# A change to a kernel

A Trainium2 kernel in raw Bass. Each change is traced through the code before it is run; then its result is given, and at the end why.

## The inputs

From the reference program:

~~~python
kernel_name = 'mk_audio_tower_d1_tok_audfeat256_r4_b0be01'
~~~

The reference program's inputs, by name, type and shape:

~~~text
x: float32 [8, 750, 64]
L0_tok_W_in: float32 [2, 64, 64]
L0_tok_b_in: float32 [2, 64]
L0_tok_W_out: float32 [2, 64, 64]
L0_tok_b_out: float32 [2, 64]
L0_tok_core_diag: float32 [64]
L0_tok_conv_filter: float32 [15]
L0_attn_Wq: float32 [64, 64]
L0_attn_Wk: float32 [64, 64]
L0_attn_Wv: float32 [64, 64]
L0_attn_Wo: float32 [64, 64]
L0_ffn_gate_w: float32 [64, 16]
L0_ffn_gate_b: float32 [16]
L0_ffn_w1: float32 [16, 64, 128]
L0_ffn_b1: float32 [16, 128]
L0_ffn_w2: float32 [16, 128, 64]
L0_ffn_b2: float32 [16, 64]
L0_ffn_gamma: float32 [64]
L0_ffn_beta: float32 [64]
~~~

## The kernel

This version passes the check below. Parts that the changes do not touch are left out, as marked.

~~~python
from contextlib import ExitStack
import concourse.bass as bass
from concourse import mybir
F32 = mybir.dt.float32
F32R = mybir.dt.float32r
I32 = mybir.dt.int32
ALU = mybir.AluOpType
ACT = mybir.ActivationFunctionType
AX = mybir.AxisListType
# ... lines 10 to 20 stand in the diff
EPS = 1e-5
class Signal:
    def __init__(self, sem, per, unit=1):
        self.sem, self.per, self.unit = sem, per, unit
    def after(self, g, k):
        return (self.per * g + k) * self.unit
def audio_tower(nc, x, w_in, b_in, w_out, b_out, core, filt, wq, wk, wv, wo,
                gate_w, gate_b, w1, b1, w2, b2, gamma, beta, out):
    B, T, D = x.shape
    TO = out.shape[1]
    E, _, F = w1.shape
    NG = B // PAIR
    NT = T // TOK
# ... lines 34 to 40 stand in the diff
    with ctx:
        def sb(name, shape, dt=F32):
            return ctx.enter_context(nc.sbuf_tensor(name, shape, dt))
        def bank(name):
            return ctx.enter_context(nc.psum_tensor(name, [P, 512], F32))
        def sem(name):
            return ctx.enter_context(nc.semaphore(name))
        def signal(name, per=1, unit=1):
            return Signal(sem(name), per, unit)
        ident = sb("ident", [P, P])
# ... lines 51 to 63 left out
        wo_s = sb("wo_s", [D, D])
        wo_t = sb("wo_t", [D, D])
        w_qk = sb("w_qk", [P, P])
        w_vo = sb("w_vo", [P, P])
        minus_half = sb("minus_half", [TOK, NJ])
        causal_cap = sb("causal_cap", [TOK, TOK])
        row_pos = sb("row_pos", [TOK, NR], I32)
        row_cnt = sb("row_cnt", [TOK, NR])
# ... lines 72 to 86 stand in the diff
        b2_mean = sb("b2_mean", [NJ * E, 1])
        b2_cent = sb("b2_cent", [NJ * E, D])
# ... lines 89 to 95 left out
        xn1 = [sb(f"xn1_{i}", [TOK, NJ, D]) for i in range(NG)]
        def by_tile(buf):
            return buf[0:TOK, :].rearrange("p (c n) -> p c n", c=NT)
        xn1_t = sb("xn1_t", [P, TO])
        q_t = sb("q_t", [P, TO])
        v_s = sb("v_s", [TOK, NR, P])
# ... lines 102 to 121 stand in the diff
        h2_beta = sb("h2_beta", [TOK, NJ, D])
        y_out = sb("y_out", [TOK, NJ, D])
        cent = {k: sb(f"cent_{k}", [TOK, NJ, D]) for k in "TAF"}
        csq = {k: sb(f"csq_{k}", [TOK, NJ, D]) for k in "TAF"}
        stat = {k: sb(f"stat_{k}", [TOK, 3, NJ]) for k in "TAF"}
        z = [[bank("z00"), bank("z01")], [bank("z10"), bank("z11")]]
        y = [bank("y0"), bank("y1")]
        a0, a1 = bank("a0"), bank("a1")
# ... lines 130 to 136 left out
        ld_turn = sem("ld_turn")
        ld_b2 = sem("ld_b2")
        ld_last = sem("ld_last")
        ld_filt = sem("ld_filt")
# ... lines 141 to 150 stand in the diff
        turned = sem("turned")
        turned_ready = sem("turned_ready")
# ... lines 153 to 158 left out
        small = sem("small")
        w1_ready = sem("w1_ready")
# ... lines 161 to 174 left out
        hres_ready = signal("hres_ready")
# ... lines 176 to 178 left out
        ln_rstd = {k: signal(f"ln_rstd_{k}") for k in "TAF"}
        ln_done = {k: signal(f"ln_done_{k}") for k in "TAF"}
# ... lines 181 to 184 left out
        v_ready = signal("v_ready")
        logit_done = signal("logit_done", PAIR)
# ... lines 187 to 195 stand in the diff
        gates_made = signal("gates_made")
# ... lines 197 to 209 stand in the diff
        h2_beta_ready = signal("h2_beta_ready")
# ... lines 211 to 223 stand in the diff
                ("T", 2, 1), ("T", 3, 0), ("T", 1, 4), ("S", 0, 6), ("A", 0, 0), ("T", 2, 2), ("T", 3, 1),
# ... lines 225 to 240 stand in the diff
        def walk(stages):
            for kind, g, s in plan:
                if kind in stages:
                    stages[kind](g, s)
        block = ctx.enter_context(nc.Block())
        halves = [slice(0, HT), slice(HT, T)]
# ... lines 247 to 253 left out
        def _(sp):
            def load_x(g):
                for b in range(PAIR):
                    src = x[PAIR * g + b].rearrange("(c p) d -> p c d", p=TOK)
                    sp.dma_start(x_in[g % 2][:, :, b, :], src).then_inc(x_in_ready[g], 16)
# ... lines 259 to 275 stand in the diff
                    view = y_out[:].rearrange("p (r b) d -> p r b d", b=PAIR)
                    for b in range(PAIR):
                        dst = out[PAIR * g + b].rearrange("(r p) d -> p r d", p=TOK)
                        sp.dma_start(dst, view[:, :, b, :]).then_inc(stored.sem, 16)
            load_x(0)
            load_x(1)
            sp.wait_ge(zeroed, 1)
            for b in range(PAIR):
# ... lines 284 to 300 stand in the diff
            sp.wait_ge(stored.sem, stored.after(NG - 1, PAIR))
        @block.scalar
        def _(act):
# ... lines 304 to 307 left out
            for rows, v in ((vec_rows[0:2], b_in), (vec_rows[2:4], b_out), (vec_rows[4:5], core.unsqueeze(0))):
                n = v.shape[0]
                act.dma_start(rows, v.unsqueeze(1).broadcast_to([n, PAIR, D])).then_inc(ld_vec, 16)
            act.dma_start(bias_last[:], b_out[0].unsqueeze(0).partition_broadcast(TOK).broadcast_to([TOK, PAIR, D]))\
                .then_inc(ld_bias, 16)
            def square(k, g):
                act.wait_ge(ln_cent[k].sem, ln_cent[k].after(g, 1))
                act.activation(csq[k][:], cent[k][:], ACT.Square).then_inc(ln_sq[k].sem, 1)
            def setup(_, s):
                if s == 0:
# ... lines 318 to 326 stand in the diff
                    done, dst, said = {1: (mm1, buf_b_g, tanh1), 2: (mm2, buf_a_g, tanh2), 3: (mm3, buf_a_g, tanh3)}[s]
                    bias = vec_cols[:, (0, 1, 3)[s - 1]:(0, 1, 3)[s - 1] + 1]
                    for h in range(2):
                        act.wait_ge(done.sem, done.after(g, h + 1))
                        act.activation(dst[:, halves[h]], banks[h][:, 0:HT], ACT.Tanh,
                                       bias=bias).then_inc(said.sem, 1)
# ... lines 333 to 344 left out
            def stage_a(g, s):
# ... lines 346 to 348 left out
                elif s == 1:
                    act.wait_ge(qv_done.sem, qv_done.after(g, 1))
                    act.copy(q_t[:], a0[:, 0:TO]).then_inc(qt_ready.sem, 1)
                    act.wait_ge(qv_done.sem, qv_done.after(g, 2))
                    act.copy(v_s[:].rearrange("p r n -> p (r n)"), a1[0:TOK, 0:NR * P]).then_inc(v_ready.sem, 1)
                elif s in (2, 3):
                    b = s - 2
                    act.wait_ge(logit_done.sem, logit_done.after(g, b + 1))
                    act.activation(attn[:, b, TOK:TO], a0[0:TOK, TOK:TO], ACT.Relu).then_inc(off_ready.sem, 1)
                    act.wait_ge(diag_ready.sem, diag_ready.after(g, NR * b + 1))
                    act.activation(attn[:, b, TO + TOK:TO + 2 * TOK], a1[0:TOK, TOK:2 * TOK],
                                   ACT.Relu).then_inc(off_ready.sem, 1)
# ... lines 361 to 369 stand in the diff
                elif s == 12:
                    act.wait_ge(gates_turned.sem, gates_turned.after(g, 1))
                    if g:
                        act.wait_ge(gates_out.sem, gates_out.after(g - 1, NR))
                    act.copy(gates_t[:], a1[0:NJ * E, 0:TOK]).then_inc(gates_t_ready.sem, 1)
            def stage_f(g, s):
                if s == 0:
                    act.wait_ge(y_added.sem, y_added.after(g, E))
                    act.copy(y_t[:], y[g % 2][:, 0:TO]).then_inc(yt_ready.sem, 1)
# ... lines 379 to 394 stand in the diff
            made = [0]
            def chain(ins):
                made[0] += 1
                ins.then_inc(pool_chain, 1)
# ... lines 399 to 401 left out
            nc.gpsimd.affine_select(out=ident[:], in_=ident[:], compare_op=ALU.not_equal, fill=1.0, base=0,
                                    pattern=[[-1, P]], channel_multiplier=1).then_inc(const_pool, 1)
            nc.gpsimd.memset(filt_row[:], 0.0).then_inc(zeroed, 1)
            pool.wait_ge(zeroed, 2)
            pool.dma_start(filt_row[0:1, MID:MID + TAPS], filt.unsqueeze(0)).then_inc(ld_filt, 16)
            nc.gpsimd.memset(w_qk[:], 0.0).then_inc(zeroed, 1)
            nc.gpsimd.memset(w_vo[:], 0.0).then_inc(zeroed, 1)
            chain(nc.gpsimd.memset(causal_cap[:], BIG))
            nc.gpsimd.affine_select(out=causal_cap[:], in_=causal_cap[:], compare_op=ALU.is_ge, fill=0.0, base=0,
                                    pattern=[[1, TOK]], channel_multiplier=-1).then_inc(const_pool, 1)
            pool.wait_ge(ld_filt, 16)
            pool.dma_start(filt_pad[:], filt_row[:]).then_inc(ld_filt, 16)
# ... lines 414 to 421 stand in the diff
            for b in range(PAIR):
                chain(nc.gpsimd.memset(centring[b * D:(b + 1) * D, b * D:(b + 1) * D], -1.0 / D))
            nc.gpsimd.tensor_tensor(centring[:], centring[:], ident[:], ALU.add).then_inc(centring_ready, 1)
            pool.wait_ge(ld_filt, 32)
# ... lines 426 to 440 stand in the diff
                                        ALU.pow).then_inc(ln_rstd[k].sem, 1)
            def stage_t(g, s):
                if s == 7:
                    inverse_root("T", g)
            def stage_a(g, s):
                if s == 6:
                    inverse_root("A", g)
            def stage_f(g, s):
                if s == 0:
                    if g == 0:
                        pool.wait_ge(ld_last, 32)
                    pool.wait_ge(ln_cent["A"].sem, ln_cent["A"].after(g, 1))
                    if g:
                        pool.wait_ge(y_out_ready.sem, y_out_ready.after(g - 1, 1))
                    nc.gpsimd.tensor_tensor(h2_beta[:], h2[g % 3][:], beta_b[:].broadcast_to([TOK, NJ, D]),
# ... lines 456 to 472 stand in the diff
                def __init__(self, sig):
                    self.sig, self.k, self.g = sig, 0, None
                def at(self, g):
# ... lines 476 to 479 left out
                def __call__(self, ins):
                    self.k += 1
                    ins.then_inc(self.sig.sem, 1)
# ... lines 483 to 486 left out
            def center(k, g, src):
                link, st = chains[k].at(g), stat[k]
# ... lines 489 to 492 left out
            def variance(k, g):
                link, st = chains[k].at(g), stat[k]
# ... lines 495 to 498 left out
            def normalise(k, g, dst):
                dve.wait_ge(ln_rstd[k].sem, ln_rstd[k].after(g, 1))
                nc.vector.tensor_tensor(dst[:], cent[k][:], wide(stat[k][:, 2, :]), ALU.mult).then_inc(ln_done[k].sem, 1)
            def setup(_, s):
                if s == 8:
                    dve.wait_ge(vec_turned, 2)
                    dve.wait_ge(ld_out, 32)
                    nc.vector.scalar_tensor_tensor(out=core_abs[:], in0=vec_cols[:, 4:5], scalar=-1.0, in1=vec_cols[:, 4:5],
                                                   op0=ALU.mult, op1=ALU.max).then_inc(core_ready, 1)
                    dve.wait_ge(core_ready, 1)
                    nc.vector.tensor_scalar(w_tok[:, 3, :], w_tok[:, 3, :], core_abs[:, 0:1], None,
                                            ALU.mult).then_inc(core_ready, 1)
# ... lines 511 to 517 stand in the diff
                    for b in range(PAIR):
                        r = slice(b * D, (b + 1) * D)
                        nc.vector.tensor_copy(w_qk[r, r], a1[r, 0:D]).then_inc(prod_ready, 1)
                        nc.vector.tensor_copy(w_vo[r, r], a1[r, 128:128 + D]).then_inc(prod_ready, 1)
                elif s == 3:
                    dve.wait_ge(const_pool, 1)
                    nc.vector.tensor_reduce(own_tile[:], ident[0:NJ * E, 0:NJ * E].rearrange("p (j e) -> p j e", j=NJ),
                                            AX.X, ALU.add).then_inc(b2_diag_ready, 1)
                elif s == 4:
                    dve.wait_ge(b2_diag_ready, 1)
                    dve.wait_ge(b2_rows, 1)
                    rows = a0[0:NJ * E, 256:256 + D]
# ... lines 530 to 535 left out
                    nc.vector.tensor_tensor(b2_diag[:], b2_cent[:].unsqueeze(1).broadcast_to([NJ * E, NJ, D]),
                                            own_tile[:].unsqueeze(2).broadcast_to([NJ * E, NJ, D]),
                                            ALU.mult).then_inc(b2_diag_ready, 1)
# ... lines 539 to 541 left out
                        nc.vector.tensor_copy(conv_w[:, k, :], conv_block(k)).then_inc(conv_w_ready, 1)
                elif s == 6:
# ... lines 544 to 557 stand in the diff
                        dve.wait_ge(x_turned.sem, x_turned.after(g, h + 1))
                        nc.vector.tensor_copy(buf_a[g][:, halves[h]], banks_of(g)[h][:, 0:HT]).then_inc(xt_ready.sem, 1)
                elif s == 2:
                    for h in range(2):
                        dve.wait_ge(tanh2.sem, tanh2.after(g, h + 1))
                        nc.vector.tensor_tensor(buf_b[g][:, halves[h]], buf_a[g][:, halves[h]], buf_a[g][:, halves[h]],
                                                ALU.mult).then_inc(squared.sem, 1)
                elif s == 4:
# ... lines 566 to 568 left out
                    for h in range(2):
                        dve.wait_ge(mm4.sem, mm4.after(g, h + 1))
                        sums = banks_of(g)[h][0:TOK, 0:NR * P].rearrange("p (c n) -> p c n", c=NR)
# ... lines 572 to 580 left out
            def pick_a(link, values, best):
                link(nc.vector.tensor_reduce(best, values, AX.X, ALU.max))
                link(nc.vector.tensor_tensor(work[:, 0], values, wide(best, E), ALU.is_equal))
            def pick_b(link, chosen):
                link(nc.vector.tensor_tensor(work[:, 1], work[:, 0], prio[:].broadcast_to([TOK, NJ, E]), ALU.mult))
                link(nc.vector.tensor_reduce(top[:, 4, :], work[:, 1], AX.X, ALU.max))
                link(nc.vector.tensor_tensor(chosen, work[:, 1], wide(top[:, 4, :], E), ALU.is_equal))
# ... lines 588 to 593 stand in the diff
                    for o, src in ((TO, a1[0:TOK, 0:TOK]), (0, a0[0:TOK, 0:TOK]),
                                   (TO + 2 * TOK, a0[0:TOK, TO:TO + TOK])):
                        if o == 0:
                            dve.wait_ge(off_ready.sem, off_ready.after(g, 2 * b + 1))
                        nc.vector.scalar_tensor_tensor(out=attn[:, b, o:o + TOK], in0=src, scalar=0.0,
                                                       in1=causal_cap[:], op0=ALU.max,
                                                       op1=ALU.min).then_inc(diag_ready.sem, 1)
                elif s == 4:
                    dve.wait_ge(ctx_done.sem, ctx_done.after(g, 1))
                    for r in range(NR):
                        js = slice(PAIR * r, PAIR * (r + 1))
                        ins = nc.vector.scalar_tensor_tensor(
                            out=h2[g % 3][:, js, :].rearrange("p j d -> p (j d)"), in0=a0[0:TOK, r * P:(r + 1) * P],
                            scalar=row_inv[:, r:r + 1], in1=hres[g][:, js, :].rearrange("p j d -> p (j d)"),
                            op0=ALU.mult, op1=ALU.add)
                    link(ins)
                elif s == 5:
                    center("A", g, h2[g % 3])
# ... lines 612 to 631 stand in the diff
                    pick_b(link, pick2[:])
                elif s == 11:
                    dve.wait_ge(exp_ready.sem, exp_ready.after(g, 1))
                    link(nc.vector.tensor_scalar(top[:, 5, :], top[:, 3, :], 1.0, None, ALU.add))
                    link(nc.vector.reciprocal(top[:, 6, :], top[:, 5, :]))
# ... lines 637 to 639 left out
                    nc.vector.tensor_tensor(gates[:], work[:, 0], work[:, 1], ALU.add).then_inc(gates_made.sem, 1)
# ... lines 641 to 644 left out
            def stage_f(g, s):
                link = chains["F"].at(g)
                if s == 2:
                    dve.wait_ge(y_turned.sem, y_turned.after(g, 1))
                    nc.vector.tensor_tensor(cent["F"][:].rearrange("p j d -> p (j d)"), y[g % 2][0:TOK, 0:NJ * D],
                                            y_base[g % 2][:].rearrange("p j d -> p (j d)"),
                                            ALU.add).then_inc(ln_cent["F"].sem, 1)
                elif s == 3:
                    variance("F", g)
                elif s == 4:
                    if g == 0:
                        dve.wait_ge(ld_last, 32)
                    dve.wait_ge(ln_cent["F"].sem, ln_cent["F"].after(g, 1))
                    link(nc.vector.tensor_tensor(scaled[:], cent["F"][:], gamma_b[:].broadcast_to([TOK, NJ, D]), ALU.mult))
                    dve.wait_ge(ln_rstd["F"].sem, ln_rstd["F"].after(g, 1))
                    link(nc.vector.tensor_tensor(yn[:], scaled[:], wide(stat["F"][:, 2, :]), ALU.mult))
                    dve.wait_ge(h2_beta_ready.sem, h2_beta_ready.after(g, 1))
                    if g:
                        dve.wait_ge(stored.sem, stored.after(g - 1, PAIR))
# ... lines 664 to 677 stand in the diff
            mm = nc.tensor.matmul
            pe.wait_ge(const_pool, 1)
            def setup(_, s):
                if s == 8:
                    pe.wait_ge(ld_vec, 48)
# ... lines 683 to 693 stand in the diff
                    mm(a1[:, 128:128 + D], wv2[:].rearrange("p b d -> p (b d)"), wo_t[:],
# ... lines 695 to 701 stand in the diff
                banks = banks_of(g)
                if s == 0:
                    pe.wait_ge(x_in_ready[g], 16 * PAIR)
                    if g == 3:
                        pe.wait_ge(hres_ready.sem, hres_ready.after(0, 1))
                    for c in range(NT):
                        ins = nc.tensor.transpose(banks[c // NR][:, c % NR * TOK:(c % NR + 1) * TOK],
# ... lines 709 to 711 left out
                elif s in (1, 2, 3):
# ... lines 713 to 716 left out
                    src, ready, said = {1: (buf_a, xt_ready, mm1), 2: (buf_b, tanh1, mm2), 3: (buf_b, squared, mm3)}[s]
# ... lines 718 to 721 left out
                elif s == 4:
                    for c in range(NT):
                        if c % NR == 0:
                            pe.wait_ge(tanh3.sem, tanh3.after(g, c // NR + 1))
                        ins = mm(banks[c // NR][0:TOK, c % NR * P:(c % NR + 1) * P],
# ... lines 727 to 729 left out
                elif s == 5:
# ... lines 731 to 733 left out
                    for r in range(NR):
                        cs = [c for c in range(2 * r - 1, 2 * r + 3) if 0 <= c < NT]
                        for c in cs:
                            ins = mm(banks[0][0:TOK, r * P:(r + 1) * P], conv_w[:, c - 2 * r + 1, :],
                                     by_tile(buf_a[g])[:, c, :], start=c == cs[0], stop=c == cs[-1])
                    ins.then_inc(conv_done.sem, 1)
            def stage_a(g, s):
                if s == 0:
                    pe.wait_ge(ln_done["T"].sem, ln_done["T"].after(g, 1))
# ... lines 743 to 746 left out
                    for r in range(NR):
                        ins = nc.tensor.transpose(a0[:, r * TOK:(r + 1) * TOK],
# ... lines 749 to 751 left out
                elif s == 1:
# ... lines 753 to 758 left out
                    for r in range(NR):
                        ins = mm(a1[0:TOK, r * P:(r + 1) * P], xn1_t[:, r * TOK:(r + 1) * TOK], w_vo[:],
                                 start=True, stop=True)
                    ins.then_inc(qv_done.sem, 1)
                elif s in (2, 3):
# ... lines 764 to 771 left out
                    for m, dst in ((0, a0[0:TOK, 0:TO]), (1, a1[0:TOK, 0:2 * TOK]), (2, a0[0:TOK, TO:TO + TOK])):
                        ins = mm(dst, xn1_t[f, m * TOK:(m + 1) * TOK], q_t[f, m * TOK:TO], start=True, stop=True)
                    ins.then_inc(logit_done.sem, 1)
                elif s == 4:
                    pe.wait_ge(off_ready.sem, off_ready.after(g, 2 * PAIR))
                    pe.wait_ge(diag_ready.sem, diag_ready.after(g, NR * PAIR))
                    at = [0, TO, TO + 2 * TOK]
                    for r in range(NR):
                        for b in range(PAIR):
                            for m in range(r + 1):
                                ins = mm(a0[0:TOK, r * P + b * D:r * P + (b + 1) * D],
                                         attn[:, b, at[m] + (r - m) * TOK:at[m] + (r - m + 1) * TOK],
# ... lines 784 to 805 stand in the diff
                    nc.tensor.transpose(a1[0:NJ * E, 0:TOK], gates[:].rearrange("p j e -> p (j e)"),
                                        ident[0:TOK, 0:TOK]).then_inc(gates_turned.sem, 1)
                elif s == 13:
                    pe.wait_ge(gates_t_ready.sem, gates_t_ready.after(g, 1))
                    mm(a0[0:TOK, 0:NJ * D], gates_t[:], b2_diag[:].rearrange("p j d -> p (j d)"),
                       start=True, stop=True).then_inc(b2_done.sem, 1)
            def stage_f(g, s):
                if s == 1:
# ... lines 814 to 816 left out
                    for r in range(NR):
                        ins = mm(y[g % 2][0:TOK, r * P:(r + 1) * P], y_t[:, r * TOK:(r + 1) * TOK], centring[:],
# ... lines 819 to 839 stand in the diff
                    pe.wait_ge(ln_cent["F"].sem, ln_cent["F"].after(g - 2, 1))
                for b in range(PAIR):
                    ins = mm(y[g % 2][b * D:(b + 1) * D, 0:TO], w2_s[:, e, :], hid[:, (E * g + e) % HID, b],
                             start=e == 0, stop=e == E - 1)
                ins.then_inc(y_added.sem, 1)
# ... lines 845 to 848 left out
_OUT = ((8, 375, 64), "float32")
def kernel(**inputs):
# ... lines 851 to 856 left out
    for name in _INS:
        a = _np.ascontiguousarray(inputs[name])
        arrays[f"in_{name}_dram"] = a
        args.append(nc.dram_tensor(f"in_{name}_dram", a.shape, _mybir.dt.from_np(a.dtype), kind="ExternalInput").ap())
    args.append(nc.dram_tensor("out_dram", _OUT[0], _mybir.dt.from_np(_np.dtype(_OUT[1])), kind="ExternalOutput").ap())
# ... lines 862 to 864 left out
~~~

## The check

Each version is built for the chip and then run in the instruction-level simulator with its race detector on. The run must end, and the outputs must be finite and agree with the reference within bounds. A version can fail by a data race, a semaphore race, a deadlock, NaN or inf, wrong values, a read of memory that it has not written, or a refusal by the build. The simulator fills memory that was never written with NaN and refuses most reads of bytes that still belong to an earlier tile.

## Change 1, to the kernel above

~~~diff
--- before.py
+++ after.py
@@ -10,11 +10,10 @@
 P = 128
 TOK = 125
 PAIR = 2
-GATE_LAG = 3
-OUT_LAG = 5
-REL = 5
+GATE_LEAD = 2
+OUT_LAG = 2
+XG = 4
 HID = 3
-EARLY = 4
 CHUNKS = [0, 1, 2, 4, 6, 8, 10, 12, 14]
 ROW = 768
 BIG = 3.4028234663852886e38
@@ -34,7 +33,7 @@
     NR = TO // TOK
     NJ = NR * PAIR
     HT = T // 2
-    W = TO + 1
+    DX = D - 1
     TAPS = filt.shape[0]
     assert D * PAIR == P and F == P and T == 2 * TO and HT == NR * TOK
     ctx = ExitStack()
@@ -72,15 +71,11 @@
         row_inv = sb("row_inv", [TOK, NR])
         prio_i = sb("prio_i", [TOK, E], I32)
         prio = sb("prio", [TOK, 1, E])
-        gate_raw = sb("gate_raw", [P, E])
-        gate_s = sb("gate_s", [P, 2, E], F32R)
-        gate_bb = sb("gate_bb", [TOK, 1, E])
-        w1_raw = sb("w1_raw", [P, E, F])
-        w1_hi = sb("w1_hi", [P, E, F], F32R)
-        w1_lo = sb("w1_lo", [P, E, F], F32R)
+        gate_s = sb("gate_s", [P, PAIR, E])
+        gate_last = sb("gate_last", [P, PAIR, E])
+        w1_s = sb("w1_s", [P, E, F])
+        w1_last = sb("w1_last", [P, E, F])
         w2_s = sb("w2_s", [F, E, D])
-        b1_s = sb("b1_s", [E, F])
-        b1_col = sb("b1_col", [F, E])
         b2_s = sb("b2_s", [E, D])
         rep6 = sb("rep6", [E, NJ, E])
         own_tile = sb("own_tile", [NJ * E, NJ])
@@ -102,20 +97,19 @@
         attn = sb("attn", [TOK, PAIR, NJ * TOK])
         h2 = [sb(f"h2_{i}", [TOK, NJ, D]) for i in range(3)]
         xn2 = sb("xn2", [TOK, NJ, D])
-        split = sb("split", [TOK, NJ, 2, D], F32R)
-        xs = [sb(f"xs{i}", [P, PAIR, W], F32R) for i in range(2)]
-        logits = sb("logits", [TOK, NJ, E])
+        xa = sb("xa", [TOK, NJ, D])
+        xa_t = [sb(f"xa_t{i}", [P, TO]) for i in range(2)]
         top = sb("top", [TOK, 8, NJ])
         pick1 = sb("pick1", [TOK, NJ, E])
         pick2 = sb("pick2", [TOK, NJ, E])
-        work = sb("work", [TOK, 4, NJ, E])
+        work = sb("work", [TOK, 3, NJ, E])
         gates = sb("gates", [TOK, NJ, E])
         gates_t = sb("gates_t", [NJ * E, TOK])
         y_base = [sb(f"y_base{i}", [TOK, NJ, D]) for i in range(2)]
-        gates_dram = nc.dram_tensor("gates_dram", [NG, E, PAIR, TO], F32)
-        gate_all = sb("gate_all", [P, E, PAIR, TO])
+        gates_dram = nc.dram_tensor("gates_dram", [NG, PAIR, E, TO], F32)
+        gate_all = sb("gate_all", [P, E, TO])
+        xg = sb("xg", [P, XG, TO])
         hid = sb("hid", [F, HID, PAIR, TO])
-        rel = sb("rel", [F, REL, PAIR, TO])
         y_t = sb("y_t", [P, TO])
         scaled = sb("scaled", [TOK, NJ, D])
         yn = sb("yn", [TOK, NJ, D])
@@ -141,10 +135,10 @@
         ld_band = sem("ld_band")
         ld_attn = sem("ld_attn")
         ld_gate = sem("ld_gate")
-        ld_gate_b = sem("ld_gate_b")
         ld_w1 = sem("ld_w1")
         ld_w2 = sem("ld_w2")
         zeroed = sem("zeroed")
+        blanked = sem("blanked")
         const_pool = sem("const_pool")
         pool_chain = sem("pool_chain")
         core_ready = sem("core_ready")
@@ -187,9 +181,9 @@
         off_ready = signal("off_ready", 2 * PAIR)
         diag_ready = signal("diag_ready", NR * PAIR)
         ctx_done = signal("ctx_done")
-        split_ready = signal("split_ready")
-        split_turned = signal("split_turned", PAIR)
-        xs_ready = signal("xs_ready", PAIR)
+        xa_ready = signal("xa_ready")
+        xa_turned = signal("xa_turned")
+        xat_ready = signal("xat_ready")
         gate_done = signal("gate_done")
         diff_ready = signal("diff_ready")
         exp_ready = signal("exp_ready")
@@ -197,13 +191,12 @@
         gates_turned = signal("gates_turned")
         gates_t_ready = signal("gates_t_ready")
         gates_out = signal("gates_out", NR, 16)
-        gate_all_ready = [signal(f"gate_all_ready{k}", 1, 16) for k in range(len(CHUNKS))]
+        gate_all_ready = [signal(f"gate_all_ready{k}", PAIR, 16) for k in range(len(CHUNKS))]
         b2_done = signal("b2_done")
         y_base_ready = signal("y_base_ready")
         z_done = signal("z_done", PAIR * E)
-        hid0_ready = signal("hid0_ready", E)
-        rel_ready = signal("rel_ready", PAIR * E)
-        hid1_ready = signal("hid1_ready", E)
+        xg_ready = signal("xg_ready", E)
+        hid_ready = signal("hid_ready", PAIR * E)
         y_added = signal("y_added", E)
         yt_ready = signal("yt_ready")
         y_turned = signal("y_turned")
@@ -211,13 +204,13 @@
         y_out_ready = signal("y_out_ready")
         stored = signal("stored", PAIR, 16)
         t_chain = signal("t_chain", 2)
-        a_chain = signal("a_chain", 22)
+        a_chain = signal("a_chain", 19)
         f_chain = signal("f_chain", 3)
-        beside = {0: [("A", 1, 3)], 1: [("T", 3, 6), ("A", 1, 4), ("T", 3, 7)], 2: [("A", 1, 5)],
-                  3: [("A", 1, 6), ("T", 3, 8), ("F", -1, 0)], 4: [("A", 1, 7)], 5: [],
-                  6: [("F", -1, 1), ("A", 1, 8), ("F", -1, 2)], 7: [("A", 1, 9)], 8: [], 9: [("A", 1, 10)],
-                  10: [], 11: [("F", -1, 3), ("A", 1, 11)], 12: [("F", -1, 4)], 13: [("A", 1, 12)],
-                  14: [("A", 1, 13), ("A", 2, 0), ("F", -1, 5)], 15: [("A", 2, 1), ("A", 2, 2)]}
+        beside = {0: [("A", 1, 3)], 1: [("T", 3, 7), ("A", 1, 4)], 2: [("A", 1, 5), ("T", 3, 8)],
+                  3: [("A", 1, 6), ("F", -1, 0)], 4: [("A", 1, 7)], 5: [("A", 1, 8), ("F", -1, 1)],
+                  6: [("A", 1, 9), ("F", -1, 2)], 7: [("A", 1, 10)], 8: [("A", 1, 11)], 9: [("A", 1, 12)],
+                  10: [("A", 1, 13), ("F", -1, 3)], 11: [("F", -1, 4)], 12: [("A", 2, 0)],
+                  13: [("A", 2, 1), ("F", -1, 5)], 14: [("A", 2, 2)], 15: []}
         plan = [("T", 0, 0), ("T", 1, 0), ("S", 0, 0), ("T", 0, 1), ("S", 0, 8), ("S", 0, 5), ("T", 0, 2),
                 ("T", 1, 1), ("T", 0, 3), ("T", 0, 4), ("S", 0, 1), ("T", 1, 2), ("S", 0, 2), ("S", 0, 3),
                 ("T", 2, 0), ("T", 0, 5), ("T", 0, 6), ("T", 0, 7), ("S", 0, 4), ("T", 1, 3), ("T", 0, 8),
@@ -225,16 +218,16 @@
                 ("A", 0, 1), ("T", 1, 5), ("A", 0, 2), ("T", 2, 3), ("A", 0, 3), ("S", 0, 7), ("T", 3, 2),
                 ("A", 0, 4), ("T", 2, 4), ("A", 0, 5), ("T", 1, 6), ("T", 3, 3), ("A", 0, 6), ("T", 2, 5),
                 ("T", 1, 7), ("A", 0, 7), ("T", 3, 4), ("T", 1, 8), ("A", 0, 8), ("A", 0, 9), ("T", 3, 5),
-                ("in", 0, 0), ("A", 0, 10), ("A", 0, 11), ("in", 0, 1), ("in", 0, 2), ("A", 0, 12), ("T", 2, 6),
-                ("A", 0, 13), ("T", 2, 7), ("A", 1, 0), ("A", 1, 1), ("in", 0, 3), ("T", 2, 8), ("A", 1, 2)]
+                ("A", 0, 10), ("A", 0, 11), ("A", 0, 12), ("T", 2, 6),
+                ("A", 0, 13), ("T", 2, 7), ("A", 1, 0), ("A", 1, 1), ("T", 2, 8), ("T", 3, 6), ("A", 1, 2)]
+        plan += [("gate", 0, e) for e in range(GATE_LEAD)]
         for n in range(NG * E + OUT_LAG):
             g, e = n // E, n % E
-            if EARLY <= n < NG * E:
+            if n + GATE_LEAD < NG * E:
+                plan.append(("gate", (n + GATE_LEAD) // E, (n + GATE_LEAD) % E))
+            if n < NG * E:
                 plan.append(("in", g, e))
-            if 0 <= n - GATE_LAG < NG * E:
-                plan.append(("gate", (n - GATE_LAG) // E, (n - GATE_LAG) % E))
-            if n < NG * E:
-                plan += [(k, g + d, s) for k, d, s in beside[e] if 0 <= g + d < NG]
+                plan += [(k, g + d, s) for k, d, s in beside[e] if 0 <= g + d < NG and (k != "T" or g == 0)]
             if n >= OUT_LAG:
                 plan.append(("out", (n - OUT_LAG) // E, (n - OUT_LAG) % E))
         plan += [("F", NG - 1, s) for s in range(6)]
@@ -259,17 +252,17 @@
             def stage_a(g, s):
                 if s == 12:
                     sp.wait_ge(gates_t_ready.sem, gates_t_ready.after(g, 1))
-                    rows = gates_dram[g].rearrange("e b (r p) -> r b e p", r=NR)
+                    rows = gates_dram[g].rearrange("b e (r p) -> r b e p", r=NR)
                     for r in range(NR):
                         sp.dma_start(rows[r], gates_t[r * PAIR * E:(r + 1) * PAIR * E, :]).then_inc(gates_out.sem, 16)
                     sp.wait_ge(gates_out.sem, gates_out.after(g, NR))
                     for k, (e0, e1) in enumerate(zip(CHUNKS, CHUNKS[1:] + [E])):
                         if g:
-                            sp.wait_ge(hid0_ready.sem, hid0_ready.after(g - 1, e1))
-                            sp.wait_ge(hid1_ready.sem, hid1_ready.after(g - 1, e1))
-                        src = gates_dram[g, e0:e1].rearrange("e b t -> (e b t)")
-                        sp.dma_start(gate_all[:, e0:e1].rearrange("p e b t -> p (e b t)"),
-                                     src.partition_broadcast(P)).then_inc(gate_all_ready[k].sem, 16)
+                            sp.wait_ge(xg_ready.sem, xg_ready.after(g - 1, e1))
+                        for b in range(PAIR):
+                            sp.dma_start(gate_all[b * D:(b + 1) * D, e0:e1, :],
+                                         gates_dram[g, b, e0:e1].partition_broadcast(D))\
+                                .then_inc(gate_all_ready[k].sem, 16)
             def stage_f(g, s):
                 if s == 5:
                     sp.wait_ge(y_out_ready.sem, y_out_ready.after(g, 1))
@@ -284,17 +277,21 @@
                 sp.dma_start(w_tok[b * D:(b + 1) * D, 2:4, b * D:(b + 1) * D],
                              w_out.rearrange("n d m -> d n m")).then_inc(ld_out, 16)
             sp.dma_start(wo_s[:], wo).then_inc(ld_turn, 16)
-            sp.dma_start(b1_s[:], b1).then_inc(ld_turn, 16)
             sp.dma_start(wq2[:], wq.unsqueeze(1).broadcast_to([D, PAIR, D])).then_inc(ld_attn, 16)
             sp.dma_start(wv2[:], wv.unsqueeze(1).broadcast_to([D, PAIR, D])).then_inc(ld_attn, 16)
             sp.dma_start(wk_s[:], wk).then_inc(ld_attn, 16)
             sp.dma_start(w2_s[:], w2.rearrange("e f h -> f e h")).then_inc(ld_w2, 16)
             sp.wait_ge(x_turned.sem, x_turned.after(0, 2))
             load_x(2)
+            sp.wait_ge(blanked, 3)
             for b in range(PAIR):
-                sp.dma_start(w1_raw[b * D:(b + 1) * D, :, :], w1.rearrange("e h f -> h e f")).then_inc(ld_w1, 16)
-            for b in range(PAIR):
-                sp.dma_start(gate_raw[b * D:(b + 1) * D, :], gate_w).then_inc(ld_gate, 16)
+                at, last = slice(b * D, b * D + DX), slice(b * D + DX, (b + 1) * D)
+                sp.dma_start(gate_s[at, b, :], gate_w[0:DX]).then_inc(ld_gate, 16)
+                sp.dma_start(gate_s[last, b, :], gate_b.unsqueeze(0)).then_inc(ld_gate, 16)
+                sp.dma_start(gate_last[at, b, :], gate_w[DX].partition_broadcast(DX)).then_inc(ld_gate, 16)
+                sp.dma_start(w1_s[at], w1[:, 0:DX, :].rearrange("e h f -> h e f")).then_inc(ld_w1, 16)
+                sp.dma_start(w1_s[last], b1.unsqueeze(0)).then_inc(ld_w1, 16)
+                sp.dma_start(w1_last[at], w1[:, DX, :].partition_broadcast(DX)).then_inc(ld_w1, 16)
             sp.wait_ge(x_turned.sem, x_turned.after(1, 2))
             load_x(3)
             walk({"A": stage_a, "F": stage_f})
@@ -318,9 +315,6 @@
                     act.wait_ge(vec_turned, 1)
                     act.copy(vec_cols[:], a1[:, 0:5]).then_inc(vec_turned, 1)
                     act.wait_ge(vec_turned, 2)
-                elif s == 7:
-                    act.wait_ge(ld_w1, 32)
-                    act.copy(w1_hi[:], w1_raw[:]).then_inc(w1_ready, 1)
             def stage_t(g, s):
                 banks, buf_a_g, buf_b_g = banks_of(g), buf_a[g], buf_b[g]
                 if s in (1, 2, 3):
@@ -361,9 +355,8 @@
                 elif s == 5:
                     square("A", g)
                 elif s == 8:
-                    for b in range(PAIR):
-                        act.wait_ge(split_turned.sem, split_turned.after(g, b + 1))
-                        act.copy(xs[g % 2][:, b, 0:TO], (a0, a1)[b][:, 0:TO]).then_inc(xs_ready.sem, 1)
+                    act.wait_ge(xa_turned.sem, xa_turned.after(g, 1))
+                    act.copy(xa_t[g % 2][:], a0[:, 0:TO]).then_inc(xat_ready.sem, 1)
                 elif s == 10:
                     act.wait_ge(diff_ready.sem, diff_ready.after(g, 1))
                     act.activation(top[:, 3, :], top[:, 2, :], ACT.Exp).then_inc(exp_ready.sem, 1)
@@ -379,16 +372,12 @@
                 elif s == 2:
                     square("F", g)
             def expert(g, e):
-                if g == 0 and e == 0:
-                    act.wait_ge(turned_ready, 2)
                 n = E * g + e
+                if n >= HID:
+                    act.wait_ge(y_added.sem, n - HID + 1)
                 for b in range(PAIR):
                     act.wait_ge(z_done.sem, z_done.after(g, PAIR * e + b + 1))
-                    if n >= REL:
-                        gated = (hid0_ready, hid1_ready)[b]
-                        act.wait_ge(gated.sem, n - REL + 1)
-                    act.activation(rel[:, n % REL, b], z[e % 2][b][:, 0:TO], ACT.Relu,
-                                   bias=b1_col[:, e:e + 1]).then_inc(rel_ready.sem, 1)
+                    act.activation(hid[:, n % HID, b], z[e % 2][b][:, 0:TO], ACT.Relu).then_inc(hid_ready.sem, 1)
             walk({"S": setup, "T": stage_t, "A": stage_a, "F": stage_f, "in": expert})
         @block.gpsimd
         def _(pool):
@@ -414,8 +403,10 @@
             nc.gpsimd.iota(row_pos[:], pattern=[[TOK, NR]], base=0, channel_multiplier=1).then_inc(const_pool, 1)
             nc.gpsimd.iota(prio_i[:], pattern=[[-1, E]], base=E, channel_multiplier=0).then_inc(const_pool, 1)
             nc.gpsimd.memset(minus_half[:], -0.5).then_inc(const_pool, 1)
-            for buf in xs:
-                nc.gpsimd.memset(buf[:, :, TO:W].bitcast(F32), 0.0).then_inc(const_pool, 1)
+            nc.gpsimd.memset(gate_s[:], 0.0).then_inc(blanked, 1)
+            nc.gpsimd.memset(gate_last[:], 0.0).then_inc(blanked, 1)
+            nc.gpsimd.memset(w1_last[:], 0.0).then_inc(blanked, 1)
+            nc.gpsimd.memset(xa[:], 1.0).then_inc(const_pool, 1)
             pool.wait_ge(const_pool, 1)
             nc.gpsimd.tensor_copy(rep6[:], ident[0:E, 0:E].unsqueeze(1).broadcast_to([E, NJ, E])).then_inc(const_pool, 1)
             chain(nc.gpsimd.memset(centring[:], 0.0))
@@ -426,15 +417,13 @@
             shifts = bass.AP(filt_pad, 0, [[1, TOK], [1, BANDW]])
             pool.dma_start(band[:, 0:BANDW], shifts).then_inc(ld_band, 16)
             pool.dma_start(b2_s[:], b2).then_inc(ld_b2, 16)
-            pool.dma_start(gate_bb[:, 0, :], gate_b.partition_broadcast(TOK)).then_inc(ld_gate_b, 16)
             pool.dma_start(gamma_b[:, 0, :], gamma.partition_broadcast(TOK)).then_inc(ld_last, 16)
             pool.dma_start(beta_b[:, 0, :], beta.partition_broadcast(TOK)).then_inc(ld_last, 16)
             pool.wait_ge(const_pool, 5)
             def setup(_, s):
                 if s == 7:
-                    pool.wait_ge(w1_ready, 1)
-                    nc.gpsimd.tensor_tensor(w1_lo[:], w1_raw[:], w1_hi[:].bitcast(F32),
-                                            ALU.subtract).then_inc(w1_ready, 1)
+                    pool.wait_ge(ld_w1, 16 * 3 * PAIR)
+                    nc.gpsimd.tensor_tensor(w1_s[:], w1_s[:], w1_last[:], ALU.subtract).then_inc(w1_ready, 1)
             def inverse_root(k, g):
                 pool.wait_ge(ln_var[k].sem, ln_var[k].after(g, 1))
                 nc.gpsimd.tensor_tensor(stat[k][:, 2, :], stat[k][:, 1, :], minus_half[:],
@@ -456,17 +445,7 @@
                                             ALU.add).then_inc(h2_beta_ready.sem, 1)
                 elif s == 3:
                     inverse_root("F", g)
-            def gate(g, e):
-                n = E * g + e
-                pool.wait_ge(rel_ready.sem, rel_ready.after(g, PAIR * e + 2))
-                if e in CHUNKS:
-                    k = CHUNKS.index(e)
-                    pool.wait_ge(gate_all_ready[k].sem, gate_all_ready[k].after(g, 1))
-                if n >= HID:
-                    pool.wait_ge(y_added.sem, n - HID + 1)
-                nc.gpsimd.tensor_tensor(hid[:, n % HID, 1], rel[:, n % REL, 1], gate_all[:, e, 1],
-                                        ALU.mult).then_inc(hid1_ready.sem, 1)
-            walk({"S": setup, "T": stage_t, "A": stage_a, "F": stage_f, "gate": gate})
+            walk({"S": setup, "T": stage_t, "A": stage_a, "F": stage_f})
         @block.vector
         def _(dve):
             class Chain:
@@ -511,7 +490,6 @@
                 elif s == 1:
                     dve.wait_ge(turned, 1)
                     nc.vector.tensor_copy(wo_t[:], a0[0:D, 0:D]).then_inc(turned_ready, 1)
-                    nc.vector.tensor_copy(b1_col[:], a0[:, 128:128 + E]).then_inc(turned_ready, 1)
                 elif s == 2:
                     dve.wait_ge(zeroed, 4)
                     dve.wait_ge(prod_done, 1)
@@ -544,14 +522,11 @@
                     dve.wait_ge(const_pool, 4)
                     nc.vector.tensor_scalar(row_cnt[:], row_pos[:], 1.0, None, ALU.max).then_inc(small, 1)
                     nc.vector.tensor_copy(prio[:, 0, :], prio_i[:]).then_inc(small, 1)
-                    dve.wait_ge(ld_gate_b, 16)
-                    dve.wait_ge(ld_gate, 32)
-                    nc.vector.tensor_copy(gate_s[:, 0, :], gate_raw[:]).then_inc(small, 1)
+                    dve.wait_ge(ld_gate, 16 * 3 * PAIR)
+                    nc.vector.tensor_tensor(gate_s[:], gate_s[:], gate_last[:], ALU.subtract).then_inc(small, 1)
                     dve.wait_ge(small, 3)
                     nc.vector.reciprocal(row_inv[:], row_cnt[:]).then_inc(small, 1)
-                    nc.vector.tensor_tensor(gate_s[:, 1, :], gate_raw[:], gate_s[:, 0, :].bitcast(F32),
-                                            ALU.subtract).then_inc(small, 1)
-                    dve.wait_ge(small, 5)
+                    dve.wait_ge(small, 4)
             def stage_t(g, s):
                 if s == 0:
                     for h in range(2):
@@ -588,6 +563,7 @@
             def stage_a(g, s):
                 link = chains["A"].at(g)
                 first, second = top[:, 0, :], top[:, 1, :]
+                logits = a1[0:TOK, 0:NJ * E].rearrange("p (j e) -> p j e", e=E)
                 if s in (2, 3):
                     b = s - 2
                     dve.wait_ge(logit_done.sem, logit_done.after(g, b + 1))
@@ -612,20 +588,19 @@
                 elif s == 6:
                     variance("A", g)
                 elif s == 7:
+                    if g == 0:
+                        dve.wait_ge(const_pool, 6)
+                    dve.wait_ge(ln_rstd["A"].sem, ln_rstd["A"].after(g, 1))
+                    nc.vector.tensor_tensor(xa[:, :, 0:DX], cent["A"][:, :, 0:DX],
+                                            stat["A"][:, 2, :].unsqueeze(2).broadcast_to([TOK, NJ, DX]),
+                                            ALU.mult).then_inc(xa_ready.sem, 1)
                     normalise("A", g, xn2)
-                    dve.wait_ge(ln_done["A"].sem, ln_done["A"].after(g, 1))
-                    link(nc.vector.tensor_copy(split[:, :, 0, :], xn2[:]))
-                    nc.vector.tensor_tensor(split[:, :, 1, :], xn2[:], split[:, :, 0, :].bitcast(F32),
-                                            ALU.subtract).then_inc(split_ready.sem, 1)
                 elif s == 9:
                     dve.wait_ge(gate_done.sem, gate_done.after(g, 1))
-                    sums = a0[0:TOK, 0:NJ * 2 * E].rearrange("p (j s e) -> p j s e", s=2, e=E)
-                    link(nc.vector.tensor_tensor(work[:, 3], sums[:, :, 1, :], gate_bb[:].broadcast_to([TOK, NJ, E]), ALU.add))
-                    link(nc.vector.tensor_tensor(logits[:], sums[:, :, 0, :], work[:, 3], ALU.add))
-                    pick_a(link, logits[:], first)
+                    pick_a(link, logits, first)
                     pick_b(link, pick1[:])
                 elif s == 10:
-                    link(nc.vector.scalar_tensor_tensor(out=work[:, 2], in0=pick1[:], scalar=-BIG, in1=logits[:],
+                    link(nc.vector.scalar_tensor_tensor(out=work[:, 2], in0=pick1[:], scalar=-BIG, in1=logits,
                                                         op0=ALU.mult, op1=ALU.add))
                     pick_a(link, work[:, 2], second)
                     nc.vector.tensor_tensor(top[:, 2, :], second, first, ALU.subtract).then_inc(diff_ready.sem, 1)
@@ -664,14 +639,14 @@
                     nc.vector.tensor_tensor(y_out[:], yn[:], h2_beta[:], ALU.add).then_inc(y_out_ready.sem, 1)
             def gate(g, e):
                 n = E * g + e
-                dve.wait_ge(rel_ready.sem, rel_ready.after(g, PAIR * e + 1))
                 if e in CHUNKS:
                     k = CHUNKS.index(e)
-                    dve.wait_ge(gate_all_ready[k].sem, gate_all_ready[k].after(g, 1))
-                if n >= HID:
-                    dve.wait_ge(y_added.sem, n - HID + 1)
-                nc.vector.tensor_tensor(hid[:, n % HID, 0], rel[:, n % REL, 0], gate_all[:, e, 0],
-                                        ALU.mult).then_inc(hid0_ready.sem, 1)
+                    dve.wait_ge(gate_all_ready[k].sem, gate_all_ready[k].after(g, PAIR))
+                if e == 0:
+                    dve.wait_ge(xat_ready.sem, xat_ready.after(g, 1))
+                if n >= XG:
+                    dve.wait_ge(z_done.sem, PAIR * (n - XG + 1))
+                nc.vector.tensor_tensor(xg[:, n % XG], xa_t[g % 2][:], gate_all[:, e], ALU.mult).then_inc(xg_ready.sem, 1)
             walk({"S": setup, "T": stage_t, "A": stage_a, "F": stage_f, "gate": gate})
         @block.tensor
         def _(pe):
@@ -683,11 +658,10 @@
                     nc.tensor.transpose(a1[:, 0:5], vec_rows[:].rearrange("n b d -> n (b d)"), ident[0:5, 0:5])\
                         .then_inc(vec_turned, 1)
                 elif s == 1:
-                    pe.wait_ge(ld_turn, 32)
-                    nc.tensor.transpose(a0[0:D, 0:D], wo_s[:], ident[0:D, 0:D])
-                    nc.tensor.transpose(a0[:, 128:128 + E], b1_s[:], ident[0:E, 0:E]).then_inc(turned, 1)
+                    pe.wait_ge(ld_turn, 16)
+                    nc.tensor.transpose(a0[0:D, 0:D], wo_s[:], ident[0:D, 0:D]).then_inc(turned, 1)
                 elif s == 2:
-                    pe.wait_ge(turned_ready, 2)
+                    pe.wait_ge(turned_ready, 1)
                     pe.wait_ge(vec_turned, 2)
                     pe.wait_ge(ld_attn, 48)
                     mm(a1[:, 0:D], wq2[:].rearrange("p b d -> p (b d)"), wk_s[:], start=True, stop=True)
@@ -695,7 +669,7 @@
                        start=True, stop=True).then_inc(prod_done, 1)
                 elif s == 4:
                     pe.wait_ge(ld_b2, 16)
-                    pe.wait_ge(const_pool, 8)
+                    pe.wait_ge(const_pool, 7)
                     mm(a0[0:NJ * E, 256:256 + D], rep6[:].rearrange("p j e -> p (j e)"), b2_s[:],
                        start=True, stop=True).then_inc(b2_rows, 1)
             def stage_t(g, s):
@@ -784,22 +758,19 @@
                                          v_s[:, m, b * D:(b + 1) * D], start=m == 0, stop=m == r)
                     ins.then_inc(ctx_done.sem, 1)
                 elif s == 8:
-                    pe.wait_ge(split_ready.sem, split_ready.after(g, 1))
-                    for b in range(PAIR):
-                        for r in range(NR):
-                            ins = nc.tensor.transpose(
-                                (a0, a1)[b][:, r * TOK:(r + 1) * TOK],
-                                split[:, PAIR * r + b].rearrange("p s d -> p (s d)").bitcast(F32),
-                                ident[0:TOK, 0:TOK])
-                        ins.then_inc(split_turned.sem, 1)
+                    pe.wait_ge(xa_ready.sem, xa_ready.after(g, 1))
+                    for r in range(NR):
+                        ins = nc.tensor.transpose(a0[:, r * TOK:(r + 1) * TOK],
+                                                  xa[:, PAIR * r:PAIR * (r + 1)].rearrange("p b d -> p (b d)"),
+                                                  ident[0:TOK, 0:TOK])
+                    ins.then_inc(xa_turned.sem, 1)
                 elif s == 9:
                     if g == 0:
-                        pe.wait_ge(small, 5)
-                    pe.wait_ge(xs_ready.sem, xs_ready.after(g, PAIR))
-                    for j in range(NJ):
-                        r, b = j // PAIR, j % PAIR
-                        ins = mm(a0[0:TOK, j * 2 * E:(j + 1) * 2 * E], xs[g % 2][:, b, r * TOK:(r + 1) * TOK],
-                                 gate_s[:].rearrange("p s e -> p (s e)"), start=True, stop=True)
+                        pe.wait_ge(small, 4)
+                    pe.wait_ge(xat_ready.sem, xat_ready.after(g, 1))
+                    for r in range(NR):
+                        ins = mm(a1[0:TOK, r * PAIR * E:(r + 1) * PAIR * E], xa_t[g % 2][:, r * TOK:(r + 1) * TOK],
+                                 gate_s[:].rearrange("p b e -> p (b e)"), start=True, stop=True)
                     ins.then_inc(gate_done.sem, 1)
                 elif s == 12:
                     pe.wait_ge(gates_made.sem, gates_made.after(g, 1))
@@ -819,21 +790,20 @@
                                  start=True, stop=True)
                     ins.then_inc(y_turned.sem, 1)
             def expert_in(g, e):
-                if e == 0:
-                    pe.wait_ge(xs_ready.sem, xs_ready.after(g, PAIR))
-                    if g == 0:
-                        pe.wait_ge(w1_ready, 2)
-                        pe.wait_ge(hres_ready.sem, hres_ready.after(1, 1))
-                if g == 0 and e == 1:
+                n = E * g + e
+                if n == 0:
+                    pe.wait_ge(w1_ready, 1)
+                    pe.wait_ge(hres_ready.sem, hres_ready.after(1, 1))
+                if n == 1:
                     pe.wait_ge(hres_ready.sem, hres_ready.after(NG - 1, 1))
+                if n >= 2:
+                    pe.wait_ge(hid_ready.sem, PAIR * (n - 1))
+                pe.wait_ge(xg_ready.sem, n + 1)
                 for b in range(PAIR):
-                    if g or e >= 2:
-                        pe.wait_ge(rel_ready.sem, rel_ready.after(g, PAIR * (e - 2) + b + 1))
-                    mm(z[e % 2][b][:, 0:W], w1_hi[:, e, :], xs[g % 2][:, b, :], start=True, stop=False)
-                    mm(z[e % 2][b][:, 0:W], w1_lo[:, e, :], xs[g % 2][:, b, :], start=False, stop=True).then_inc(z_done.sem, 1)
+                    f = slice(b * D, (b + 1) * D)
+                    mm(z[e % 2][b][:, 0:TO], w1_s[f, e, :], xg[f, n % XG], start=True, stop=True).then_inc(z_done.sem, 1)
             def expert_out(g, e):
-                pe.wait_ge(hid0_ready.sem, hid0_ready.after(g, e + 1))
-                pe.wait_ge(hid1_ready.sem, hid1_ready.after(g, e + 1))
+                pe.wait_ge(hid_ready.sem, hid_ready.after(g, PAIR * (e + 1)))
                 if g == 0 and e == 0:
                     pe.wait_ge(ld_w2, 16)
                 if g >= 2 and e == 0:
~~~

### Trace

1. Hunks in order.
- Constants: GATE_LAG, REL and EARLY go; GATE_LEAD=2, OUT_LAG=2, XG=4 appear; HID stays 3. W becomes DX=D-1=63.
- SBUF: w1_raw/hi/lo become w1_s, w1_last; gate_s [P,2,E] F32, gate_last; split/xs/logits/rel go; xa, xa_t[2], xg come; gate_all halves; gates_dram is [NG,PAIR,E,TO].
- Semaphores: blanked, xa_ready, xa_turned, xat_ready, xg_ready(E), hid_ready(2E); gate_all_ready per PAIR; a_chain 22 to 19.
- Plan and `beside` are rewritten.
- SP: gate scatter, chunk loads, weight loads. ACT: one xa copy, relu straight into hid. Pool: blanking memsets, w1 subtract, no gate stage. DVE: gate_s subtract, xa, logits from a1, gate multiply before w1. PE: one transpose set, gate matmul to a1, K=64 expert matmuls.

2. Algebra. Is gate*relu(W x + b) kept? The gates are top-2 softmax weights, non-negative, so relu(W(gx)+gb) is equal. xn2 is centred with no gamma (`normalise` multiplies cent by rstd), so x63 = -sum(x0..x62), and the W rows become W_h - W_63. Row 63 of each half holds b1 with a subtrahend of 0, and xa channel 63 is 1.0. After the multiply by gate_all that channel holds the gate, so the bias is gated too. The rounding difference is of fp32 size. A near-tie in top-2 could flip, but the old hi/lo split was also only an approximation of fp32.

3. Weight bytes. For b=0, at=0:63 and last=63:64; for b=1, 64:127 and 127:128. w1_s is fully written by the DMAs. w1_last, gate_s and gate_last are memset, each incrementing blanked, and SP has `sp.wait_ge(blanked, 3)`. There are three DMAs per b on each of ld_gate and ld_w1, so the waits of 16*3*2=96 ask for the full total. Shapes: gate_s[last,b,:] is [1,16] against gate_b.unsqueeze(0); w1_s[last] is [1,16,128] against b1.unsqueeze(0). A 2-D source to partition_broadcast already occurs in the bias_last load.

4. Counters in setup. const_pool: ident 1, cap 2, iotas 3 and 4, minus_half 5, xa 6, rep6 7. DVE waits 6 before writing xa and PE waits 7 before rep6: both fit. small: 1, 2, gate_s 3, row_inv 4; PE waits 4. ld_turn now has one DMA and a wait of 16. turned_ready has one increment and a wait of 1. Pool's w1_ready is a single increment with a wait of 1. All agree.

5. a_chain. The removed links are the split copy and the two logits adds: 3, and 22-3=19. The `ln_done["A"]` wait on DVE went too. Does a later DVE read of xn2 need it? The reader is probably y_base at stage 13, in lines not shown. Between them stage 9 issues chain links; stage 4 links only its last of three instructions, so a later in-order DVE completion serves for earlier ones (ScalarE and VectorE queues are strict FIFO in the Trainium skill's PSUM page). Several linked operations stand between, so the gap closes.

6. PSUM. PE stage 8 writes a0[:,0:375]; its earlier reader, DVE h2 at stage 4, precedes xa_ready. Stage 9 writes a1[0:125, 0:96] in three blocks of 32 columns: j*E+e with j=2r+b, matching `p (j e)`. The block-diagonal gate_s separates the b halves. Could PE overwrite logits before stage 10 reads them? The next a1 write is stage 12, behind gates_made, issued after stages 10 and 11 on DVE. The operands are legal: the scalar_tensor_tensor has only one PSUM input. The stage 13 write to a0 follows ACT's read through xat_ready.

7. Expert matmul. `w1_s[f, e, :]` and `xg[f, n % XG]` both start at 64b, K=64, output [128,375] within one bank. The two row tiles use separate banks z[e%2][0] and z[e%2][1], so the tiling warning about row tiles sharing a bank does not bite. Bank reuse: n=2 waits hid_ready >= 2, both relus of n=0; n=63 waits 124, experts 0..61. Good.

8. Rings. xg: DVE n=4 waits z_done >= 2, so n=0 is consumed; n=63 waits 120, 0..59 consumed. hid: ACT n=3 waits y_added >= 1, out(0) finished; out(0) is planned at iteration 2, before in(3). xa_t[g%2]: ACT's write for g=2 follows xa_ready(2), which DVE issues after gate(0,15); PE's own gate reads precede its transpose. xa itself: DVE rewrites it after gate_done(g-1), later than xa_turned(g-1).

9. gate_all. dst [64, e1-e0, 375] matches gates_dram[g,b,e0:e1] broadcast over 64. Two DMAs per chunk; DVE waits (2g+2)*16. For g+1, SP waits xg_ready(g, e1), after DVE both waited and read, so increments cannot mix. The scatter rows[r] is [b,e,p] with gates_t rows r*32+b*16+e, in the right order.

10. Deadlock question: SP at A(g+1,12), loop e=9, waits for xg_ready(g,16), which DVE gives only at e=13. Does DVE need SP in between? F(g-1,4) at e=11 waits stored(g-2), whose SP store sits in the previous loop at e=13, ahead of this blocked item. gate(g,15) needs the chunk k=8 loaded for g, also earlier. gate(g+1,0) at e=14 needs chunk 0, released by xg(g,1). No cycle.

11. PE in(0,1) waits hres_ready for g=3. Its producer is in lines not shown. The passing plan had in(0,1) ahead of DVE's T(3,6), with A(1,3) between them needing PE past in(0,1), so the increment must come by stage 5, and T(3,5) is still in the preamble. out(0,0), now at n=2, still follows that wait, which covers T2's banks. T(3,7) and T(3,8) at e=1 and 2 precede A(3,0).

12. Moved F and A stages. y[g%2]: out(g-1,15) lands at loop g e=1, F(g-1,0) at e=3. y_base of the same parity is read at e=6 and rewritten at e=10 on DVE. h2[(g+1)%3] is rewritten at e=1 after DVE waited h2_beta_ready(g-2) in the loop before. All ordered. SBUF use shrinks by tens of KiB per partition.

13. Weighing: no fault was found. The riskiest new access is ACT's direct write to hid[:, n % 3], with SP's reload of gate_all next; they are closed by `act.wait_ge(y_added.sem, n - HID + 1)` and `sp.wait_ge(xg_ready.sem, ...)`. Remaining doubt lies in top-2 near-ties and unseen lines. The forecast is that it should pass.

Verdict before the run: it passes the check (chance of passing: 85 in 100).

### Result

The version passed the check. It also gave the right result on a Trainium2 chip.

## Why change 1 passed

A near version deadlocked:

~~~text
DeadlockException: Deadlock detected!
simulate(): machine quiescent with 55 timeline(s) still parked — deadlock:
  core 0 I-1493: parked on SemWait { wait: SyncWait { sync_type: semaphore, id: 116, ant_name: Some("const_pool"), wait_mode: sem_ge_imm, wait_value: Some(8), wait_reg: None }, receive_overhead_ns: 29 }
  core 0 I-256: parked on SemWait { wait: SyncWait { sync_type: semaphore, id: 140, ant_name: Some("mm3"), wait_mode: sem_ge_imm, wait_value: Some(3), wait_reg: None }, receive_overhead_ns: 8 }
[cut]
~~~

From that version to this one:

~~~diff
--- before.py
+++ after.py
@@ -420,5 +420,5 @@
             pool.dma_start(gamma_b[:, 0, :], gamma.partition_broadcast(TOK)).then_inc(ld_last, 16)
             pool.dma_start(beta_b[:, 0, :], beta.partition_broadcast(TOK)).then_inc(ld_last, 16)
-            pool.wait_ge(const_pool, 4)
+            pool.wait_ge(const_pool, 5)
             def setup(_, s):
                 if s == 7:
@@ -590,5 +590,5 @@
                 elif s == 7:
                     if g == 0:
-                        dve.wait_ge(const_pool, 5)
+                        dve.wait_ge(const_pool, 6)
                     dve.wait_ge(ln_rstd["A"].sem, ln_rstd["A"].after(g, 1))
                     nc.vector.tensor_tensor(xa[:, :, 0:DX], cent["A"][:, :, 0:DX],
@@ -670,5 +670,5 @@
                 elif s == 4:
                     pe.wait_ge(ld_b2, 16)
-                    pe.wait_ge(const_pool, 8)
+                    pe.wait_ge(const_pool, 7)
                     mm(a0[0:NJ * E, 256:256 + D], rep6[:].rearrange("p j e -> p (j e)"), b2_s[:],
                        start=True, stop=True).then_inc(b2_rows, 1)
~~~

The easiest place to break was the count on `const_pool`. The two `xs` memsets are gone and one `xa` memset replaces them, so the printed increments are: `ident` 1, `causal_cap` 2, the two iotas 3 and 4, `minus_half` 5, `xa` 6, `rep6` 7. The total falls from 8 to 7. PE's `pe.wait_ge(const_pool, 7)` before the `rep6` matmul matches that total.

The near version kept `pe.wait_ge(const_pool, 8)`. Its message shows I-1493 parked on `const_pool` with `wait_value: Some(8)`, which no increment can supply. That PE stops in setup stage 4 follows from the code. The parked `mm3` wait is likely a consequence, since `mm3` also comes from PE.

DVE's wait also differs. With `dve.wait_ge(const_pool, 5)`, `minus_half` completes the count, so this wait no longer covers the `xa` memset to 1.0 before DVE's write of channels 0 to 62. The order would then rest on other waits, such as the `ln_rstd` wait that follows, which a later Pool instruction satisfies. Whether that is enough was not run on its own. `dve.wait_ge(const_pool, 6)` includes the memset.

The deciding rule comes from the code: a wait must not exceed the increments supplied. The message confirms it.

The gating itself holds because the top-2 gates are non-negative, and channel 63 carries `b1` through `xa` = 1.0. Ring reuse in `hid` is held by `act.wait_ge(y_added.sem, n - HID + 1)`.

The trace in hindsight. Step 4 decided it: it lists `xa` as 6 and `rep6` as 7 and matches DVE's 6 and PE's 7. Of these, the message shows a failure only for PE's old value of 8; DVE's 5 was not run on its own. It leaves out Pool's own wait of 5, which also fits `minus_half`.

Recounts agree: 22-3=19 chain links, 96 for six weight DMAs, 120 and 124 at n=63. Step 5 (xn2's reader), step 11 (the `hres_ready` producer) and the `y_base` part of step 12 rest on left-out lines. The pass and the chip run settle the top-2 doubt of step 2 for these inputs. They also agree with step 10's finding of no cycle.

To carry over. When a change replaces several initialising writes that count on one shared semaphore, renumber its increments in issue order and check every wait: none above the new total, and each high enough to include the write it protects.
